# A change to a kernel

A Trainium2 kernel in raw Bass. Each change is traced through the code before it is run; then its result is given, and at the end why.

## The inputs

The reference program's inputs, by name, type and shape:

~~~text
x: float32 [16, 128, 128]
ctx_1024: float32 [16, 128, 128]
fside_BxSx4_0: float32 [16, 128, 4]
mask_Bx1x1xS2_ik0: int32 [16, 1, 1, 128]
g_xattn: float32 [2]
g_ffn: float32 [2]
L0_xattn_Wq: float32 [1024, 128]
L0_xattn_bq: float32 [1024]
L0_xattn_Wk: float32 [1024, 128]
L0_xattn_bk: float32 [1024]
L0_xattn_Wv: float32 [1024, 128]
L0_xattn_bv: float32 [1024]
L0_xattn_Wo: float32 [128, 1024]
L0_xattn_bo: float32 [128]
L0_xattn_Wg: float32 [16, 8]
L0_xattn_bg: float32 [16]
L0_ffn_router_prob: float32 [4, 256, 4]
L0_ffn_norm_w: float32 [128]
L0_ffn_norm_b: float32 [128]
L0_ffn_q_w: float32 [128, 128]
L0_ffn_q_b: float32 [128]
L0_ffn_k_w: float32 [128, 128]
L0_ffn_k_b: float32 [128]
L0_ffn_v_w: float32 [128, 128]
L0_ffn_v_b: float32 [128]
L0_ffn_o_w: float32 [128, 128]
L0_ffn_o_b: float32 [128]
L1_xattn_Wq: float32 [128, 128]
L1_xattn_bq: float32 [128]
L1_xattn_Wk: float32 [128, 128]
L1_xattn_bk: float32 [128]
L1_xattn_Wv: float32 [128, 128]
L1_xattn_bv: float32 [128]
L1_xattn_Wo: float32 [128, 128]
L1_xattn_bo: float32 [128]
L1_xattn_rel_emb: float32 [257, 16]
L1_ffn_router_w: float32 [8, 128]
L1_ffn_router_b: float32 [8]
L1_ffn_W: float32 [8, 128, 256]
L1_ffn_V: float32 [8, 128, 256]
L1_ffn_W_out: float32 [8, 256, 128]
~~~

## The kernel

This version passes the check below. Parts that the changes do not touch are left out, as marked.

~~~python
import math
from contextlib import ExitStack
import numpy as np
import concourse.bass as bass
from concourse import mybir
F32 = mybir.dt.float32
I32 = mybir.dt.int32
U32 = mybir.dt.uint32
ALU = mybir.AluOpType
ACT = mybir.ActivationFunctionType
AX = mybir.AxisListType
B, S, D = 16, 128, 128
NH, DK = 16, 64
PAIRS = NH * DK // 128
NF, NPF = 8, 16
NC = S // NPF
EPS = 1e-5
GMIN = 1e-6
NEG = -1e30
# ... lines 20 to 26 left out
ROW = D + 3
LAST = B - 1
# ... lines 29 to 32 left out
def over_batches(eng, body, tail=1, head=1):
    for b in range(2 * head):
        body(b, b % 2, b, b // 2)
    with eng.Fori(head, B // 2 - tail) as it:
        body(it * 2, 0, None, it)
        body(it * 2 + 1, 1, None, it)
    for b in range(B - 2 * tail, B):
        body(b, b % 2, b, b // 2)
# ... lines 41 to 43 left out
        self.NS = slots
        self.dh = width
        self.nested = nested
# ... lines 47 to 58 left out
        self.s_qke = sem(f"s_qke_{name}")
# ... lines 60 to 62 left out
        self.s_Ve = sem(f"s_Ve_{name}")
# ... lines 64 to 67 left out
        self.s_h = sem(f"s_h_{name}")
        self.s_rs = sem(f"s_rs_{name}")
        self.s_rsr = sem(f"s_rsr_{name}")
        self.s_x = sem(f"s_x_{name}")
        self.s_w = sem(f"s_w_{name}")
        self.s_cst = sem(f"s_cst_{name}")
# ... lines 74 to 95 left out
def build_program(nc, A, out, stop=99):
    ctx = ExitStack()
    with ctx:
# ... lines 99 to 109 left out
        X = sb("X", [128, B, D])
        ident = sb("ident", [128, 128])
        gates = sb("gates", [128, 4])
# ... lines 113 to 130 left out
        Gc = [sb(f"Gc{i}", [128, NC, S]) for i in range(2)]
# ... lines 132 to 135 left out
        bq = sb("bq", [128, PAIRS])
# ... lines 137 to 146 left out
        hS = [sb(f"hS{i}", [128, 128]) for i in range(2)]
# ... lines 148 to 165 left out
        s_qk = sem("s_qk"); s_qke = sem("s_qke"); s_ke = sem("s_ke"); s_G = sem("s_G"); s_Ge = sem("s_Ge")
        s_V = sem("s_V"); s_Ve = sem("s_Ve"); s_st = sem("s_st"); s_mv = sem("s_mv"); s_var = sem("s_var")
        s_rstd = sem("s_rstd"); s_h = sem("s_h"); s_ctx = [sem("s_ctx0"), sem("s_ctx1")]
        s_rs = sem("s_rs")
        s_gd = [sem("s_gd0"), sem("s_gd1")]
        s_x1 = sem("s_x1")
        s_out = sem("s_out")
        NEST, REL = Stage(sem, "nest", 2, 16, True), Stage(sem, "rel", 4, 8, False)
# ... lines 174 to 177 left out
        def unit(i, shape):
            v = Eflat[:, 2048 * i:2048 * i + shape[0] * shape[1]]
            return v.rearrange("p (a m) -> p a m", a=shape[0])
# ... lines 181 to 187 stand in the diff
            st.hm = sb(f"hm_{n}", [128, heads])
        BM = [unit(2 + i, [NH, 128]) for i in range(2)]
        bias1 = unit(4, [NH, 128])
        mneg = unit(5, [B, 128])
        mrow = unit(6, [B, 128])
        valid = sb("valid", [128, B])
# ... lines 194 to 199 left out
        gob = valM[:, 12, :]
        gwide = valM[:, 13, :]
        nwT = sb("nwT", [128, 128]); nbT = sb("nbT", [128, 128])
        nwb = sb("nwb", [128, 2])
        wideT = sb("wideT", [128, 128])
        wide = sb("wide", [128, 128])
        xg = nc.dram_tensor("slot_rows", (SLOTS, ROW), F32).ap()
        blank = sb("blank", [128, ROW])
        Rows = Eflat[:, 6 * 2048:6 * 2048 + B * ROW].rearrange("p (n r) -> p n r", n=B)
# ... lines 209 to 218 left out
        base = tile(1)[:, 32:40]
# ... lines 220 to 229 left out
        token = tile(7)[:, 0:B]
        owner = tile(7)[:, B:2 * B]
        ustrict, ones = valM[:, 14, :], valM[:, 15, :]
# ... lines 233 to 238 left out
        m_w = sem("m_w"); m_st = sem("m_st"); m_mv = sem("m_mv"); m_rstd = sem("m_rstd"); m_h = sem("m_h")
# ... lines 240 to 248 left out
        GD = 16 * 8
        block = ctx.enter_context(nc.Block())
        def vjob(b, i):
            return 2 + i if isinstance(b, int) and b < 0 else b * 5 + (6 + i)
        def xrow(n):
# ... lines 254 to 260 stand in the diff
                pool.wait_ge(s_var, n + 1)
                nc.gpsimd.tensor_tensor(r[:, par:par + 1], r[:, par:par + 1], mhalf[:], ALU.pow).then_inc(s_rstd, 1)
            def residual(n, par):
                pool.wait_ge(st.s_tx, n + 1)
                nc.gpsimd.tensor_tensor(tmpx, tmpx, gob, ALU.add).then_inc(st.s_res, 1)
                pool.wait_ge(st.s_res, n * 2 + 1)
                nc.gpsimd.tensor_tensor(xrow(n), xrow(n), tmpx, ALU.add).then_inc(st.s_res, 1)
            def norm_bias(n, par):
                pool.wait_ge(st.s_Ve, st.job_of_h(n) + 1)
# ... lines 270 to 275 stand in the diff
                                        st.hm[:].unsqueeze(2).to_broadcast([128, heads, 128]), ALU.mult).then_inc(st.s_kz, 1)
            def bias(n, par):
# ... lines 278 to 294 stand in the diff
            else:
                for n in range(3):
                    std(n, n % 2, *std1)
                bias(0, 0)
                keys(0, 0)
            def body(b, par, known, it):
# ... lines 301 to 322 left out
                        route_scatter(pool, m_place)
            if st.nested:
                over_batches(pool, body, 2)
# ... lines 326 to 332 stand in the diff
                nc.scalar.activation(q2[par], bA[:, 0:128], ACT.Identity, bias=st.bq[:], scale=scale)
# ... lines 334 to 341 stand in the diff
                    b = b - 1
                u = b * st.NS + g
                act.wait_ge(st.s_T, u + 1)
                wait(act, st.s_Of, u - 1)
                nc.scalar.copy(PT[g % 2][:].rearrange("p j q -> p (j q)"), bP2[g % 2][:, :]).then_inc(st.s_Te, 1)
            def gated(n, par):
# ... lines 348 to 359 stand in the diff
                    at = st.at(g, par)
                    act.wait_ge(st.s_mx, u + 1)
                    if st.nested:
# ... lines 363 to 373 left out
                    m_score = None if st.nested else route_steps(par, known, it)[1]
                    if m_score is not None and g == 1:
                        route_row(act, m_score)
                    if st.nested and g == 0 and (known is None or known + 3 <= LAST):
# ... lines 378 to 406 stand in the diff
                V_.memset(spare[:, par:par + 1], 0.0)
                V_.bn_aggr(out2[:, par, :], six[:, par, :]).then_inc(s_mv, 1)
            def stats1(n, par):
                stats(n, par, xrow(n), st6, mv, st.s_st, st.s_mv)
            def norm1(n, par, dst, s_done):
                dve.wait_ge(st.s_rstd, n + 1)
                V_.tensor_scalar(dst, xrow(n), mv[:, par, 0:1], rstd[:, par:par + 1], ALU.subtract,
                                 ALU.mult).then_inc(s_done, 1)
            def inner_stats(n, par):
                if not isinstance(n, int) or n >= 2:
                    dve.wait_ge(st.s_tx, n - 1)
                norm1(n, par, h1[par], st.s_h1)
                dve.wait_ge(st.s_h1, n + 1)
                stats(n, par, h1[par], st62, mv2, st.s_st2, st.s_mv2)
            def inner_norm(n, par):
                dve.wait_ge(st.s_rstd2, n + 1)
                if not isinstance(n, int) or n >= 2:
                    dve.wait_ge(st.s_V, st.job_of_h(n - 2) + 1)
                V_.tensor_scalar(hS[par][:], h1[par], mv2[:, par, 0:1], rstd2[:, par:par + 1], ALU.subtract,
                                 ALU.mult).then_inc(st.s_h, 1)
            def evict_h(n, par, job):
                dve.wait_ge(st.s_V, job + 1)
                if not st.nested:
                    V_.tensor_copy(hTs[par][:], bV[:, 0:128]).then_inc(st.s_Ve, 1)
                    return
                V_.tensor_tensor(hTs[par][:], bV[:, 0:128], nwT[:], ALU.mult).then_inc(st.s_Ve, 1)
            def evict_v(par, job):
                dve.wait_ge(st.s_V, job + 1)
                V_.tensor_tensor(V2[par], bV[:, 0:128], st.bv[:], ALU.add).then_inc(st.s_Ve, 1)
            def evict_o(b, g, par):
# ... lines 437 to 441 left out
                dve.wait_ge(st.s_Of, b * NS + (g + 1))
                dve.wait_ge(st.s_rs, b * NS + (g + 1))
                w = 4 * st.dh
                V_.tensor_tensor(O2[:, w * g:w * g + w].rearrange("p (j d) -> p j d", j=4),
                                 bO[:, 0:w].rearrange("p (j d) -> p j d", j=4),
                                 rs[:, at, :].unsqueeze(2).to_broadcast([128, 4, st.dh]), ALU.mult).then_inc(st.s_Oe, 1)
            def evict_ot(n):
                dve.wait_ge(st.s_ot, n + 1)
                V_.tensor_copy(OT2, bY1[:, 0:128]).then_inc(st.s_ote, 1)
            def evict_y(n):
                dve.wait_ge(st.s_y, n + 1)
                if st.nested:
                    if not isinstance(n, int) or n >= 1:
                        dve.wait_ge(st.s_x, n)
                    V_.tensor_tensor(tmpy, bY1[:, 0:128], gwide, ALU.mult).then_inc(st.s_ye, 1)
                    dve.wait_ge(st.s_res, n * 2 + 2)
                    dve.wait_ge(st.s_ye, n + 1)
                    V_.tensor_tensor(xrow(n), xrow(n), tmpy, ALU.add).then_inc(st.s_x, 1)
                else:
# ... lines 461 to 463 left out
                    V_.tensor_tensor(xrow(n), xrow(n), st.bo[:], ALU.add).then_inc(st.s_x, 1)
            def invert(b, g, par):
# ... lines 466 to 470 left out
                dve.wait_ge(st.s_exp, b * NS + (g + 1))
                V_.reciprocal(rs[:, at, :], sums[:, at, :]).then_inc(st.s_rsr, 1)
                dve.wait_ge(st.s_rsr, b * NS + (g + 1))
                if st.nested:
                    reach = wide[:].rearrange("p (h d) -> p h d", d=st.dh)[:, 4 * g:4 * g + 4, 0]
                    V_.tensor_tensor(rs[:, at, :], rs[:, at, :], reach, ALU.mult).then_inc(st.s_rs, 1)
# ... lines 477 to 499 stand in the diff
                src = bS[g % 2][:, :].rearrange("p (j k) -> p j k", j=4)
                if not st.nested:
# ... lines 502 to 504 left out
                    V_.tensor_tensor(P4[g][:], src, BM[par][:, 4 * g:4 * g + 4, :], ALU.add).then_inc(st.s_add, 1)
                    dve.wait_ge(st.s_add, u + 1)
# ... lines 507 to 513 stand in the diff
                if st.nested:
                    if known not in (0, 1):
                        evict_o(b, -3, par)
                    top(b, 1, par)
                    if not first:
                        invert(b, -1, par)
                    if known not in (0, 1):
                        evict_ot(b - 2)
                    if three:
# ... lines 523 to 528 stand in the diff
                        evict_h(b + 2, par, st.job_of_h(b + 2))
                    if one:
                        top(b + 1, 0, 1 - par)
                    invert(b, 0, par)
                    if known not in (0, 1):
                        evict_y(b - 2)
                    if four:
# ... lines 536 to 541 stand in the diff
                    if g == 3 and not first:
                        evict_ot(b - 1)
                    if not (first and g < 3):
                        evict_o(b, g - 3, par)
# ... lines 546 to 565 left out
                    if m_place is not None and g == 0:
                        route_count(dve, m_place)
                    if m_place is not None and g == 1:
                        route_slots(dve, m_place)
                    if g == 3 and not first:
# ... lines 571 to 602 stand in the diff
            def job_h(n, par, job):
                pe.wait_ge(st.s_h, n + 1)
                wait(pe, st.s_Ve, job)
                nc.tensor.transpose(bV[:, 0:128], hS[par][:], ident[:]).then_inc(st.s_V, 1)
            def source(par):
                return hTs[par] if st.nested else ctxS[par]
            def job_v(n, par, job):
                wait(pe, st.s_Ve, job)
                mm(bV[:, 0:128], source(par)[:], st.W[2][:]).then_inc(st.s_V, 1)
            def job_qk(n, par, hjob, half):
                if st.nested:
                    pe.wait_ge(st.s_hb, n + 1)
                else:
                    pe.wait_ge(st.s_Ve, hjob + 1)
                if not st.nested:
                    pe.wait_ge(st.s_ctx[par], (half + 1) * 16)
                wait(pe, st.s_qke, n)
                mm(bA[:, 0:128], st.W[0][:], hTs[par][:])
                mm(bA[:, 128:256], st.W[1][:], source(par)[:]).then_inc(st.s_qk, 1)
            def job_s(b, g, par):
                u = b * NS + g
                if g == 0:
                    pe.wait_ge(st.s_kz, b + 1)
                wait(pe, st.s_exp if st.nested else st.s_add, u - 1)
                mm(bS[g % 2][:, :], q2[par], st.KZ[par][:, 4 * g:4 * g + 4, :].rearrange("p h k -> p (h k)")
                   ).then_inc(st.s_S, 1)
            def job_t(b, g, par):
# ... lines 630 to 639 left out
            def job_pv(b, g, par):
# ... lines 641 to 644 left out
                pe.wait_ge(st.s_Te, b * NS + (g + 1))
                wait(pe, st.s_Oe, b * NS + g)
                if g == 0:
                    pe.wait_ge(st.s_Ve, st.job_of_v(b) + 1)
# ... lines 649 to 652 left out
            def job_ot(n):
                pe.wait_ge(st.s_Oe, n * NS + NS)
                wait(pe, st.s_ye, n)
                nc.tensor.transpose(bY1[:, 0:128], O2, ident[:]).then_inc(st.s_ot, 1)
# ... lines 657 to 671 stand in the diff
                if st.nested:
                    job_s(b, 1, par)
                    if not first:
                        job_t(b, -1, par)
                    if known not in (0, 1):
                        job_ot(b - 2)
                    if not first:
# ... lines 679 to 684 stand in the diff
                    if known not in (0, 1):
                        job_y(b - 2)
                    if not first:
                        job_pv(b, -1, par)
                    if one:
# ... lines 690 to 695 stand in the diff
                    if one or g < 3:
                        job_s(*after(st, b, g, par, it)[:3])
                    if not (first and g == 0):
# ... lines 699 to 715 left out
                    if g == 1 and one:
                        job_v(b + 1, 1 - par, st.job_of_v(b + 1))
                    if g == 2 and two:
# ... lines 719 to 737 stand in the diff
            return due(3, it - 1), due(4, it - 2), due(5, it - 2), due(6, it - 3)
        def rows(m):
            return bass.ds(m * 2, 2)
# ... lines 741 to 745 left out
        def route_norm(dve, m):
            dve.wait_ge(m_rstd, m + 1)
            wait(dve, m_row, m)
            for j in range(2):
                nc.vector.tensor_scalar(hN[:, j, :], xrow(m * 2 + j), mv_r[:, j, 0:1], rstd_r[:, j:j + 1], ALU.subtract,
                                        ALU.mult).then_inc(m_h, 1)
        def route_evict(dve, m):
            dve.wait_ge(m_T, m + 1)
            nc.vector.tensor_copy(hR.rearrange("p n d -> p (n d)"), bA[:, 0:256]).then_inc(m_Te, 1)
        def route_scores(dve, m):
            dve.wait_ge(m_L, m + 1)
            nc.vector.tensor_tensor(scores, bA[:, 0:16].rearrange("p (n e) -> p n e", n=2),
                                    rb.unsqueeze(1).to_broadcast([128, 2, NE]), ALU.add).then_inc(m_Le, 1)
        def route_choose(dve, m):
# ... lines 760 to 776 left out
        def route_count(dve, m):
            V_ = nc.vector
            def then(ins, i):
                ins.then_inc(m_co, 1)
                dve.wait_ge(m_co, m * 6 + (i + 1))
            dve.wait_ge(m_pre, m + 1)
            then(V_.tensor_tensor(pos, bV[:, 0:16].rearrange("p (n e) -> p n e", n=2),
                                  base.unsqueeze(1).to_broadcast([128, 2, NE]), ALU.add), 0)
            V_.tensor_tensor(base, base, bV[:, 16:24], ALU.add).then_inc(m_pos, 1)
        def route_slots(dve, m):
# ... lines 787 to 801 left out
        def route_scatter(pool, m):
# ... lines 803 to 806 left out
            for n in (2 * m, 2 * m + 1):
                for k in range(2):
                    nc.gpsimd.indirect_dma_start(
                        out=xg, out_offset=bass.IndirectOffsetOnAxis(ap=slot_u[:, n, k:k + 1], axis=0),
                        in_=Rows[:, n, :], in_offset=None, bounds_check=SLOTS - 1, oob_is_err=False).then_inc(m_put, 16)
        def route_row(act, m):
            act.wait_ge(m_h, m * 2 + 2)
            nc.scalar.copy(Rows[:, rows(m), 0:D], hN).then_inc(m_row, 1)
        def route_transpose(pe, m, qk):
            pe.wait_ge(m_h, m * 2 + 2)
            pe.wait_ge(REL.s_qke, qk)
            wait(pe, m_Le, m)
            nc.tensor.transpose(bA[:, 0:128], hN[:, 0, :], ident[:])
            nc.tensor.transpose(bA[:, 128:256], hN[:, 1, :], ident[:]).then_inc(m_T, 1)
        def route_logits(pe, m):
            pe.wait_ge(m_Te, m + 1)
            nc.tensor.matmul(bA[:, 0:8], hR[:, 0, :], rwT, start=True, stop=True)
            nc.tensor.matmul(bA[:, 8:16], hR[:, 1, :], rwT, start=True, stop=True).then_inc(m_L, 1)
        def route_prefix(pe, m, jobs):
            pe.wait_ge(m_cnt, m + 1)
            pe.wait_ge(REL.s_Ve, jobs)
# ... lines 828 to 833 left out
            mm(2, ones, 1, start=False).then_inc(m_pre, 1)
        def experts_sp(sp):
            sp.wait_ge(REL.s_x, B)
            sp.dma_start(out.rearrange("b t d -> t b d"), X[:]).then_inc(s_out, 16)
# ... lines 838 to 943 left out
        def _(sp):
# ... lines 945 to 970 left out
            def spread(b1, par, known):
                for hg in range(2):
                    wait(sp, s_Ge, b1 * 4 + (2 * hg + 2))
                    wait(sp, s_P, (b1 - 1) * 4)
                    for h in range(8):
                        sp.dma_start(G[par][:, 8 * hg + h, :],
                                     Gc[hg][NPF * h:NPF * h + NPF, :, :].rearrange("n c m -> n (c m)")).then_inc(s_gd[hg], 16)
            load_ctx(0, 0, 0)
            load_ctx(1, 1, 1)
            def body(b, par, known, it):
# ... lines 981 to 984 left out
            sp.wait_ge(s_x1, B)
            sp.wait_ge(s_G, 4 * B)
            sp.dma_start(bias1, A["rel_bias"]).then_inc(REL.s_w, 16)
            sp.dma_start(mrow.bitcast(I32), A["mask"].partition_broadcast(128)).then_inc(REL.s_w, 16)
            if stop >= 4:
                for dst, name in ((We, "W_e"), (Ve, "V_e"), (Wout, "W_out"), (rwT, "rwT"), (ustrict, "ustrict")):
                    sp.dma_start(dst[:] if dst in (We, Ve, Wout) else dst, A[name]).then_inc(m_w, 16)
                sp.dma_start(token.bitcast(I32), A["token"]).then_inc(m_w, 16)
                sp.dma_start(owner, A["owner"].partition_broadcast(128)).then_inc(m_w, 16)
                sp.dma_start(blank[:].bitcast(I32), A["blank"].partition_broadcast(128)).then_inc(m_w, 16)
                for dst, name in ((rb, "rb"), (iota8, "iota8")):
                    sp.dma_start(dst, A[name].partition_broadcast(128)).then_inc(m_w, 16)
                sp.wait_ge(m_w, 16 * 10)
                sp.dma_start(xg.rearrange("(a p) r -> p a r", p=128),
                             blank[:].unsqueeze(1).to_broadcast([128, SLOTS // 128, ROW])).then_inc(m_fill, 16)
            def rel_ctx(n, par, known):
                if known is None or known >= 2:
                    wait(sp, REL.s_V, REL.job_of_v(n - 2) + 1)
                else:
                    sp.wait_ge(s_x1, B)
                sp.dma_start(ctxS[par][:], A["ctxT"][:, bass.ds(n, 1) if not isinstance(n, int) else slice(n, n + 1), :]
                             .rearrange("d a t -> d (a t)")).then_inc(REL.s_ctx[par], 16)
            if stop >= 3:
                rel_ctx(0, 0, 0)
                rel_ctx(1, 1, 1)
                def body(b, par, known, it):
# ... lines 1011 to 1013 left out
            if stop < 4:
                sp.wait_ge([None, s_x1, NEST.s_x, REL.s_x][stop], B)
                sp.dma_start(out.rearrange("b t d -> t b d"), X[:]).then_inc(s_out, 16)
# ... lines 1017 to 1020 left out
        def _(pool):
# ... lines 1022 to 1061 left out
            def body(b, par, known, it):
                if known is None or known + 3 <= LAST:
                    turns(b + 3, 1 - par)
                if known is None or known + 5 <= LAST:
                    relations(b + 5, 1 - par)
                if known is None or known + 3 <= LAST:
# ... lines 1068 to 1076 stand in the diff
        def _(act):
            act.wait_ge(s_ld, 32)
            nc.scalar.activation(gates[:], graw[:], ACT.Tanh).then_inc(s_xb, 1)
# ... lines 1080 to 1095 left out
            def evict_qk(b1, par, g):
                act.wait_ge(s_qk, b1 * 4 + (g + 1))
                for i in range(2):
                    t = 2 * g + i
                    last = nc.scalar.activation(qS[par][:, t, :], bA[:, 128 * i:128 * i + 128], ACT.Identity,
                                                bias=bq[:, t:t + 1], scale=DK ** -0.5)
                last.then_inc(s_qke, 1)
            def evict_g(b1, g):
                hg, half = g // 2, g % 2
                act.wait_ge(s_G, b1 * 4 + (g + 1))
                if not isinstance(b1, int) or b1 > 0:
                    wait(act, s_gd[hg], b1 * GD)
                nc.scalar.activation(Gc[hg][:, 4 * half:4 * half + 4, :].rearrange("p c m -> p (c m)"), bG[:, :],
                                     ACT.Identity, bias=bgp[:, hg:hg + 1]).then_inc(s_Ge, 1)
# ... lines 1110 to 1113 left out
            def body(b, par, known, it):
                for g in range(4):
# ... lines 1116 to 1128 left out
                        sines(b + 2, par)
                    if known is None or known < LAST:
                        evict_g(b + 1, g)
# ... lines 1132 to 1144 stand in the diff
        def _(dve):
            chain = [0]
            def link(ins):
                chain[0] += 1
                ins.then_inc(s_c, 1)
                dve.wait_ge(s_c, chain[0])
# ... lines 1151 to 1225 left out
            def norm(n, par):
# ... lines 1227 to 1229 left out
                V_.tensor_scalar(hS[par][:], xb, mv[:, par, 0:1], rstd[:, par:par + 1], ALU.subtract,
                                 ALU.mult).then_inc(s_h, 1)
            def evict_h(par, job):
                dve.wait_ge(s_V, job + 1)
                V_.tensor_copy(hTs[par][:], bV[:, 0:128]).then_inc(s_Ve, 1)
            def evict_v(par, g, job):
                dve.wait_ge(s_V, job + 1)
                V_.tensor_tensor(Vs[par][:, 256 * g:256 * g + 256], bV[:, 0:256], bvb[:, 256 * g:256 * g + 256],
                                 ALU.add).then_inc(s_Ve, 1)
            def evict_k(b1, par, g):
                dve.wait_ge(s_qke, b1 * 4 + (g + 1))
# ... lines 1241 to 1245 left out
                last.then_inc(s_ke, 1)
            def evict_o(b, g):
                while g < 0:
                    g += 4
                    b = b - 1
                dve.wait_ge(s_Of, b * 4 + (g + 1))
                dve.wait_ge(s_rs, b * 4 + (g + 1))
                V_.tensor_tensor(Os[:, 4 * g:4 * g + 4, :], bO[:, 0:256].rearrange("p (j d) -> p j d", j=4),
                                 rs[:, g, :].unsqueeze(2).to_broadcast([128, 4, DK]), ALU.mult).then_inc(s_Oe, 1)
            def evict_ot(n, half):
                dve.wait_ge(s_ot, n * 2 + (half + 1))
                V_.tensor_copy(OTs[:, 4 * half:4 * half + 4, :].rearrange("p t q -> p (t q)"), bY1[:, :]).then_inc(s_ote, 1)
            def evict_y(n):
                dve.wait_ge(s_y, n + 1)
                V_.scalar_tensor_tensor(xrow(n), bY1[:, 0:128], gates[:, 0:1], xrow(n), ALU.mult, ALU.add).then_inc(s_ye, 1)
                dve.wait_ge(s_ye, n + 1)
                V_.tensor_tensor(xrow(n), xrow(n), bob[:], ALU.add).then_inc(s_x1, 1)
# ... lines 1263 to 1275 left out
            def top(b, g):
                u = b * 4 + g
                dve.wait_ge(s_S, u + 1)
                wait(dve, s_exp, u - 1)
                V_.tensor_reduce(nmx[:, g % 2, :], bS[g % 2][:, :].rearrange("p (j k) -> p j k", j=4), AX.X,
                                 ALU.max, negate=True).then_inc(s_mx, 1)
            top(0, 0)
            def body(b, par, known, it):
                for g in range(4):
# ... lines 1285 to 1301 left out
                    if g % 2 == 0:
                        dve.wait_ge(s_gd[g // 2], (b + 1) * GD)
# ... lines 1304 to 1318 left out
                    if g == 0 and four:
                        magnitude(b + 4, par)
                    if g == 1 and four:
# ... lines 1322 to 1329 stand in the diff
            evict_y(B - 2)
            evict_o(B, -3)
            evict_o(B, -2)
            evict_o(B, -1)
            evict_ot(LAST, 0)
# ... lines 1335 to 1343 stand in the diff
        def _(pe):
            M = nc.tensor.matmul
            def mm(o, l, r, start=True, stop=True):
                return M(o, l, r, start=start, stop=stop)
            def job_h(n, par, job):
                pe.wait_ge(s_h, n + 1)
                wait(pe, s_Ve, job)
                nc.tensor.transpose(bV[:, 0:128], hS[par][:], ident[:]).then_inc(s_V, 1)
            def job_v(n, par, g, job, half):
                if g == 0:
                    pe.wait_ge(s_ctx[par], (half + 1) * 16)
                wait(pe, s_Ve, job)
                mm(bV[:, 0:256], ctxS[par][:], WvT[:, 256 * g:256 * g + 256]).then_inc(s_V, 1)
            def job_qk(n, par, g, hjob, half):
                if g == 0:
                    pe.wait_ge(s_Ve, hjob + 1)
                    pe.wait_ge(s_ctx[par], (half + 1) * 16)
                wait(pe, s_ke, n * 4 + g)
# ... lines 1362 to 1368 left out
            def job_g(n, par, g):
                if g == 0:
                    pe.wait_ge(s_sin, n + 1)
                wait(pe, s_Ge, n * 4 + g)
# ... lines 1373 to 1375 left out
            def job_t(b, g):
# ... lines 1377 to 1385 left out
            def job_pv(b, g, par):
# ... lines 1387 to 1392 left out
                if g == 0:
                    wait(pe, s_Ve, vjob(b - 1, 3) + 1)
# ... lines 1395 to 1398 left out
            def job_ot(n, half):
# ... lines 1400 to 1409 left out
            def job_y(n):
                pe.wait_ge(s_ote, n * 2 + 2)
                for t in range(PAIRS):
                    last = mm(bY1[:, 0:128], OTs[:, t, :], WoT[:, t, :], start=t == 0, stop=t == PAIRS - 1)
                last.then_inc(s_y, 1)
            def job_s(b, g, par):
                u = b * 4 + g
                pe.wait_ge(s_ke, u + 1)
# ... lines 1418 to 1432 left out
            def body(b, par, known, it):
                first = known == 0
                more = known is None or known < LAST
                for g in range(4):
# ... lines 1437 to 1450 left out
                    if more:
                        job_v(b + 1, 1 - par, g, vjob(b, g), it + par)
                    if not (first and g < 2):
# ... lines 1454 to 1461 stand in the diff
            job_pv(B, -2, 0)
            job_pv(B, -1, 0)
            job_ot(LAST, 0)
# ... lines 1465 to 1473 stand in the diff
         "WoT", "bq", "bk", "bv", "bo", "rel_bias", "mask", "norm_wb", "wide", "wideT"]
NAMES += ["W_e", "V_e", "W_out", "rwT", "ustrict", "rb", "iota8", "token", "owner", "blank"]
NAMES += [f"{x}_{n}" for n in ("nest", "rel") for x in ("Wq", "Wk", "Wv", "Wo", "bq", "bk", "hm", "bv", "bo")]
# ... lines 1477 to 1542 left out
~~~

## The check

Each version is built for the chip and then run in the instruction-level simulator with its race detector on. The run must end, and the outputs must be finite and agree with the reference within bounds. A version can fail by a data race, a semaphore race, a deadlock, NaN or inf, wrong values, a read of memory that it has not written, or a refusal by the build. The simulator fills memory that was never written with NaN and refuses most reads of bytes that still belong to an earlier tile.

## Change 1, to the kernel above

~~~diff
--- before.py
+++ after.py
@@ -181,7 +181,7 @@
         for st in (NEST, REL):
             n = st.name
             heads = 4 * st.NS
-            st.KZ = [unit(i, [heads, 128]) for i in range(2)]
+            st.KZ = ([Gc[i][:] for i in range(2)] if st.nested else [unit(i, [heads, 128]) for i in range(2)])
             st.W = [sb(f"W{x}_{n}", [128, 128]) for x in "qkvo"]
             st.bq, st.bk = sb(f"bq_{n}", [128, 1]), sb(f"bk_{n}", [128, 1])
             st.bv, st.bo = sb(f"bv_{n}", [128, 128]), sb(f"bo_{n}", [128, 128])
@@ -254,7 +254,7 @@
             return X[:, bass.ds(n, 1), :].rearrange("p a d -> p (a d)")
         def after(st, b, g, par, it):
             return (b, g + 1, par, it) if g < st.NS - 1 else (b + 1, 0, 1 - par, it + par)
-        def small_pool(pool, st, before):
+        def small_pool(pool, st):
             def std(n, par, s_mv, s_var, s_rstd, mvt, r):
                 pool.wait_ge(s_mv, n + 1)
                 nc.gpsimd.tensor_tensor(r[:, par:par + 1], mvt[:, par, 1:2], epst[:], ALU.add).then_inc(s_var, 1)
@@ -270,6 +270,8 @@
                 nc.gpsimd.tensor_tensor(hTs[par][:], hTs[par][:], nbT[:], ALU.add).then_inc(st.s_hb, 1)
             def keys(n, par):
                 pool.wait_ge(st.s_qke, n + 1)
+                if st.nested and isinstance(n, int) and n < 2:
+                    pool.wait_ge(s_gd[n], B * GD)
                 wait(pool, st.s_S, (n - 1) * st.NS)
                 heads = 4 * st.NS
                 nc.gpsimd.tensor_tensor(st.KZ[par], k2[par].unsqueeze(1).to_broadcast([128, heads, 128]),
@@ -278,17 +280,19 @@
                 wait(pool, st.s_add, (n - 1) * st.NS)
                 nc.gpsimd.tensor_tensor(BM[par], bias1, mneg[:, bass.ds(n, 1), :].to_broadcast([128, NH, 128]),
                                         ALU.add).then_inc(st.s_bm, 1)
-            pool.wait_ge(before, B)
             pool.wait_ge(st.s_cst, 1)
             std1 = (st.s_mv, st.s_var, st.s_rstd, mv, rstd)
             if st.nested:
                 std2 = (st.s_mv2, st.s_var2, st.s_rstd2, mv2, rstd2)
-                for n in range(3):
-                    std(n, n % 2, *std1)
-                    std(n, n % 2, *std2)
-                    residual(n, n % 2)
-                    if n < 2:
-                        norm_bias(n, n)
+                for n in range(2):
+                    std(n, n, *std1)
+                    std(n, n, *std2)
+                    residual(n, n)
+                std(2, 0, *std1)
+                norm_bias(0, 0)
+                std(2, 0, *std2)
+                norm_bias(1, 1)
+                residual(2, 0)
                 std(3, 1, *std1)
                 std(3, 1, *std2)
                 keys(0, 0)
@@ -326,7 +330,7 @@
             else:
                 for b in range(B):
                     body(b, b % 2, b, b // 2)
-        def small_act(act, st, before):
+        def small_act(act, st):
             def evict_qk(n, par):
                 act.wait_ge(st.s_qk, n + 1)
                 scale = D ** -0.5 if st.nested else st.dh ** -0.5
@@ -334,8 +338,6 @@
                 if not isinstance(n, int) or n >= 2:
                     act.wait_ge(st.s_kz, n - 1)
                 nc.scalar.activation(k2[par], bA[:, 128:256], ACT.Identity, bias=st.bk[:]).then_inc(st.s_qke, 1)
-            act.wait_ge(before, B)
-            act.wait_ge(st.s_cst, 1)
             def evict_t(b, g):
                 while g < 0:
                     g += st.NS
@@ -348,12 +350,16 @@
                 act.wait_ge(st.s_h1, n + 1)
                 wait(act, st.s_res, n * 2)
                 nc.scalar.activation(tmpx, h1[par], ACT.Identity, scale=gates[:, 1:2]).then_inc(st.s_tx, 1)
-            if st.nested:
-                for n in range(3):
-                    gated(n, n % 2)
-            evict_qk(0, 0)
-            if st.nested:
-                evict_qk(1, 1)
+            def start(step):
+                if st.nested and step == 3:
+                    act.wait_ge(st.s_cst, 1)
+                    gated(0, 0)
+                elif st.nested and step == 4:
+                    gated(1, 1)
+                elif st.nested and step == 6:
+                    gated(2, 0)
+                elif st.nested and step == 7:
+                    evict_qk(0, 0)
             def body(b, par, known, it):
                 for g in range(st.NS):
                     u = b * st.NS + g
@@ -378,29 +384,36 @@
                         gated(b + 3, 1 - par)
                     if st.nested and g == 1 and (known is None or known + 2 <= LAST):
                         evict_qk(b + 2, par)
-            over_batches(act, body, 2, 1 if st.nested else 3)
-            evict_t(B, -1)
-        def small_dve(dve, st, before, link):
+            def run(follow=None):
+                if st.nested:
+                    evict_qk(1, 1)
+                else:
+                    act.wait_ge(st.s_cst, 1)
+                    evict_qk(0, 0)
+                over_batches(act, body, 2, 1 if st.nested else 3)
+                evict_t(B, -1)
+            return start, run
+        def small_dve(dve, st, link, follow=None):
             V_ = nc.vector
             NS = st.NS
-            dve.wait_ge(before, B)
-            dve.wait_ge(st.s_w, 16 * (12 if st.nested else 11))
-            link(V_.tensor_scalar(st.bq[:], st.bq[:], D ** -0.5 if st.nested else st.dh ** -0.5, None, ALU.mult))
-            if st.nested:
-                link(V_.tensor_scalar(nwT[:], wideT[:], nwb[:, 0:1], None, ALU.mult))
-                link(V_.tensor_scalar(nbT[:], wideT[:], nwb[:, 1:2], None, ALU.mult))
-                link(V_.tensor_scalar(gwide, wide[:], gates[:, 1:2], None, ALU.mult))
-                V_.tensor_tensor(gob, gwide, st.bo[:], ALU.mult).then_inc(st.s_cst, 1)
-            else:
-                link(V_.tensor_scalar(st.bo[:], st.bo[:], gates[:, 2:3], None, ALU.mult))
-                link(V_.tensor_scalar(mneg, mrow.bitcast(I32), 0, NEG, ALU.is_equal, ALU.mult))
-                link(V_.tensor_reduce(valid[:], mneg, AX.X, ALU.max))
-                V_.tensor_scalar(valid[:], valid[:], 0.5 * NEG, None, ALU.is_gt).then_inc(st.s_cst, 1)
-                if stop >= 4:
-                    dve.wait_ge(m_w, 16 * 10)
-                    V_.tensor_copy(Rows[:, :, D + 2].bitcast(U32), token.bitcast(U32))
-                    V_.memset(base, 0.0)
-                    link(V_.memset(ones, 1.0))
+            def constants():
+                dve.wait_ge(st.s_w, 16 * (12 if st.nested else 11))
+                link(V_.tensor_scalar(st.bq[:], st.bq[:], D ** -0.5 if st.nested else st.dh ** -0.5, None, ALU.mult))
+                if st.nested:
+                    link(V_.tensor_scalar(nwT[:], wideT[:], nwb[:, 0:1], None, ALU.mult))
+                    link(V_.tensor_scalar(nbT[:], wideT[:], nwb[:, 1:2], None, ALU.mult))
+                    link(V_.tensor_scalar(gwide, wide[:], gates[:, 1:2], None, ALU.mult))
+                    V_.tensor_tensor(gob, gwide, st.bo[:], ALU.mult).then_inc(st.s_cst, 1)
+                else:
+                    link(V_.tensor_scalar(st.bo[:], st.bo[:], gates[:, 2:3], None, ALU.mult))
+                    link(V_.tensor_scalar(mneg, mrow.bitcast(I32), 0, NEG, ALU.is_equal, ALU.mult))
+                    link(V_.tensor_reduce(valid[:], mneg, AX.X, ALU.max))
+                    V_.tensor_scalar(valid[:], valid[:], 0.5 * NEG, None, ALU.is_gt).then_inc(st.s_cst, 1)
+                    if stop >= 4:
+                        dve.wait_ge(m_w, 16 * 10)
+                        V_.tensor_copy(Rows[:, :, D + 2].bitcast(U32), token.bitcast(U32))
+                        V_.memset(base, 0.0)
+                        link(V_.memset(ones, 1.0))
             def stats(n, par, src, six, out2, s_st, s_mv):
                 V_.bn_stats(six[:, par, :], src).then_inc(s_st, 1)
                 dve.wait_ge(s_st, n + 1)
@@ -477,23 +490,44 @@
                 else:
                     V_.tensor_tensor(rs[:, at, :], rs[:, at, :], valid[:, bass.ds(b, 1)].to_broadcast([128, 4]),
                                      ALU.mult).then_inc(st.s_rs, 1)
-            if st.nested:
-                for n in range(3):
-                    stats1(n, n % 2)
-                    inner_stats(n, n % 2)
-                    inner_norm(n, n % 2)
-                    if n < 2:
-                        evict_h(n, n, n)
-                stats1(3, 1)
-                inner_stats(3, 1)
-            else:
-                for n in range(3):
-                    stats1(n, n % 2)
-                    if n < 2:
-                        norm1(n, n % 2, hS[n % 2][:], st.s_h)
-                evict_h(0, 0, 0)
-                evict_h(1, 1, 1)
-            evict_v(0, 2)
+            def start(step):
+                if st.nested:
+                    if step == 0:
+                        constants()
+                    elif step == 1:
+                        stats1(0, 0)
+                    elif step == 2:
+                        inner_stats(0, 0)
+                        stats1(1, 1)
+                    elif step == 3:
+                        inner_norm(0, 0)
+                        inner_stats(1, 1)
+                    elif step == 4:
+                        inner_norm(1, 1)
+                        stats1(2, 0)
+                    elif step == 5:
+                        evict_h(0, 0, 0)
+                        inner_stats(2, 0)
+                    elif step == 6:
+                        evict_h(1, 1, 1)
+                        inner_norm(2, 0)
+                        stats1(3, 1)
+                    elif step == 7:
+                        inner_stats(3, 1)
+                elif step == 2:
+                    constants()
+                elif step == 4:
+                    stats1(0, 0)
+                    stats1(1, 1)
+                elif step == 6:
+                    norm1(0, 0, hS[0][:], st.s_h)
+                    norm1(1, 1, hS[1][:], st.s_h)
+                elif step == 7:
+                    stats1(2, 0)
+                elif step == 8:
+                    evict_h(0, 0, 0)
+                elif step == 9:
+                    evict_h(1, 1, 1)
             def top(b, g, par):
                 u = b * NS + g
                 dve.wait_ge(st.s_S, u + 1)
@@ -507,7 +541,6 @@
                     src = P4[g][:]
                 wait(dve, st.s_exp, u - 1)
                 V_.tensor_reduce(nmx[:, g % 2, :], src, AX.X, ALU.max, negate=True).then_inc(st.s_mx, 1)
-            top(0, 0, 0)
             def body(b, par, known, it):
                 first = known == 0
                 one, two, three, four = (known is None or known + n <= LAST for n in (1, 2, 3, 4))
@@ -523,6 +556,8 @@
                         inner_norm(b + 3, 1 - par)
                     if four:
                         stats1(b + 4, par)
+                    if known is not None and known >= B - 4 and follow is not None:
+                        follow(2 * (known - (B - 4)))
                     if not first:
                         evict_o(b, -2, par)
                     if two:
@@ -536,6 +571,8 @@
                         inner_stats(b + 4, par)
                     if one:
                         evict_v(1 - par, st.job_of_v(b + 1))
+                    if known is not None and known >= B - 4 and follow is not None:
+                        follow(2 * (known - (B - 4)) + 1)
                     return
                 m_stats, m_score, m_choose, m_place = route_steps(par, known, it)
                 for g in range(NS):
@@ -571,32 +608,40 @@
                         evict_y(b - 1)
                     if m_score is not None and g == 3:
                         route_scores(dve, m_score)
-            over_batches(dve, body, 2, 1 if st.nested else 3)
-            invert(B, -1, 0)
-            if NS == 4:
-                evict_o(B, -3, 0)
-                if stop >= 4:
-                    route_norm(dve, 6)
-                    route_count(dve, 5)
-                    route_slots(dve, 5)
-                evict_o(B, -2, 0)
-                if stop >= 4:
-                    route_evict(dve, 6)
-                evict_o(B, -1, 0)
-                evict_ot(LAST)
-                if stop >= 4:
-                    route_scores(dve, 6)
-                    route_choose(dve, 6)
-                evict_y(LAST)
-            else:
-                evict_o(B, -3, 0)
-                evict_ot(B - 2)
-                evict_o(B, -2, 0)
-                evict_o(B, -1, 0)
-                evict_y(B - 2)
-                evict_ot(LAST)
-                evict_y(LAST)
-        def small_pe(pe, st, before):
+            def run():
+                evict_v(0, 2)
+                top(0, 0, 0)
+                over_batches(dve, body, 2, 1 if st.nested else 3)
+                invert(B, -1, 0)
+                if NS == 4:
+                    evict_o(B, -3, 0)
+                    if stop >= 4:
+                        route_norm(dve, 6)
+                        route_count(dve, 5)
+                        route_slots(dve, 5)
+                    evict_o(B, -2, 0)
+                    if stop >= 4:
+                        route_evict(dve, 6)
+                    evict_o(B, -1, 0)
+                    evict_ot(LAST)
+                    if stop >= 4:
+                        route_scores(dve, 6)
+                        route_choose(dve, 6)
+                    evict_y(LAST)
+                else:
+                    evict_o(B, -3, 0)
+                    if follow is not None:
+                        follow(8)
+                    evict_ot(B - 2)
+                    evict_o(B, -2, 0)
+                    if follow is not None:
+                        follow(9)
+                    evict_o(B, -1, 0)
+                    evict_y(B - 2)
+                    evict_ot(LAST)
+                    evict_y(LAST)
+            return start, run
+        def small_pe(pe, st, before, follow=None):
             NS = st.NS
             def mm(o, l, r, start=True, stop=True):
                 return nc.tensor.matmul(o, l, r, start=start, stop=stop)
@@ -657,15 +702,29 @@
             def job_y(n):
                 pe.wait_ge(st.s_ote, n + 1)
                 mm(bY1[:, 0:128], OT2, st.W[3][:]).then_inc(st.s_y, 1)
-            pe.wait_ge(before, B)
-            pe.wait_ge(st.s_cst, 1)
-            job_h(0, 0, 0)
-            job_h(1, 1, 1)
-            job_qk(0, 0, 0, 0)
-            if st.nested:
-                job_qk(1, 1, 1, 0)
-            job_v(0, 0, 2)
-            job_s(0, 0, 0)
+            def start(step):
+                if st.nested:
+                    if step == 4:
+                        pe.wait_ge(s_Ve, vjob(B - 3, 4) + 5)
+                        pe.wait_ge(s_Ge, 4 * B)
+                        job_h(0, 0, 0)
+                    elif step == 5:
+                        job_h(1, 1, 1)
+                    elif step == 6:
+                        pe.wait_ge(s_ke, 4 * B)
+                        job_qk(0, 0, 0, 0)
+                    elif step == 7:
+                        job_v(0, 0, 2)
+                        job_qk(1, 1, 1, 0)
+                elif step == 7:
+                    pe.wait_ge(NEST.s_Ve, 2 * B)
+                    pe.wait_ge(NEST.s_qke, B)
+                    job_h(0, 0, 0)
+                elif step == 8:
+                    job_h(1, 1, 1)
+                elif step == 9:
+                    job_qk(0, 0, 0, 0)
+                    job_v(0, 0, 2)
             def body(b, par, known, it):
                 first = known == 0
                 one, two = (known is None or known + n <= LAST for n in (1, 2))
@@ -679,6 +738,8 @@
                         job_pv(b, -2, par)
                     if two:
                         job_h(b + 2, par, st.job_of_h(b + 2))
+                    if known is not None and known >= B - 4 and follow is not None:
+                        follow(2 * (known - (B - 4)))
                     if one:
                         job_s(b + 1, 0, 1 - par)
                     job_t(b, 0, par)
@@ -690,6 +751,8 @@
                         job_v(b + 1, 1 - par, st.job_of_v(b + 1))
                     if two:
                         job_qk(b + 2, par, st.job_of_h(b + 2), 0)
+                    if known is not None and known >= B - 4 and follow is not None:
+                        follow(2 * (known - (B - 4)) + 1)
                     return
                 _, m_score, m_choose, m_place = route_steps(par, known, it)
                 for g in range(NS):
@@ -719,19 +782,27 @@
                         job_h(b + 2, par, st.job_of_h(b + 2))
                     if m_choose is not None and g == 3:
                         route_prefix(pe, m_choose, st.job_of_h(b + 2) + 1 if two else 2 * B)
-            over_batches(pe, body, 2, 1 if st.nested else 3)
-            job_t(B, -1, 0)
-            if NS == 2:
-                job_ot(B - 2)
-            job_pv(B, -2, 0)
-            job_pv(B, -1, 0)
-            if NS == 2:
-                job_y(B - 2)
-            if NS == 4 and stop >= 4:
-                route_transpose(pe, 6, B)
-                route_logits(pe, 6)
-            job_ot(LAST)
-            job_y(LAST)
+            def run():
+                job_s(0, 0, 0)
+                pe.wait_ge(before, B)
+                over_batches(pe, body, 2, 1 if st.nested else 3)
+                job_t(B, -1, 0)
+                if NS == 2:
+                    job_ot(B - 2)
+                    if follow is not None:
+                        follow(8)
+                job_pv(B, -2, 0)
+                job_pv(B, -1, 0)
+                if NS == 2:
+                    job_y(B - 2)
+                    if follow is not None:
+                        follow(9)
+                if NS == 4 and stop >= 4:
+                    route_transpose(pe, 6, B)
+                    route_logits(pe, 6)
+                job_ot(LAST)
+                job_y(LAST)
+            return start, run
         def route_steps(par, known, it):
             def due(since, m):
                 return m if stop >= 4 and par == since % 2 and (known is None or known >= since) else None
@@ -1068,9 +1139,9 @@
                     prep(b + 3, 1 - par)
             over_batches(pool, body, 3)
             if stop >= 2:
-                small_pool(pool, NEST, s_x1)
+                small_pool(pool, NEST)
             if stop >= 3:
-                small_pool(pool, REL, NEST.s_x)
+                small_pool(pool, REL)
             if stop >= 4:
                 experts_pool(pool)
         @block.scalar
@@ -1132,13 +1203,16 @@
                         evict_qk(b + 1, 1 - par, g)
                     if g == 3 and (known is None or known + 4 <= LAST):
                         logs(b + 4, par)
+                    if known is not None and known >= B - 2:
+                        start_nest(4 * (known - (B - 2)) + g)
+            start_nest, run_nest = small_act(act, NEST)
             over_batches(act, body, 3)
             act.wait_ge(s_T, 4 * B)
             nc.scalar.copy(PT[1][:].rearrange("p j q -> p (j q)"), bP[:, :]).then_inc(s_Te, 1)
             if stop >= 2:
-                small_act(act, NEST, s_x1)
+                run_nest()
             if stop >= 3:
-                small_act(act, REL, NEST.s_x)
+                small_act(act, REL)[1]()
             if stop >= 4:
                 experts_act(act)
         @block.vector
@@ -1322,8 +1396,12 @@
                         bound(b + 4, par)
                     if g in (2, 3) and three:
                         turns_off(b + 3, 1 - par, g - 2)
+                    if known is not None and known >= B - 2:
+                        start_nest(4 * (known - (B - 2)) + g)
                 if known is None or known + 2 <= LAST:
                     evict_h(par, vjob(b, 4))
+            start_rel, run_rel = small_dve(dve, REL, link)
+            start_nest, run_nest = small_dve(dve, NEST, link, start_rel)
             over_batches(dve, body, 3)
             dve.wait_ge(s_P, 4 * B)
             V_.reciprocal(rs[:, 3, :], sums[:, 3, :]).then_inc(s_rs, 1)
@@ -1335,9 +1413,9 @@
             evict_ot(LAST, 1)
             evict_y(LAST)
             if stop >= 2:
-                small_dve(dve, NEST, s_x1, link)
+                run_nest()
             if stop >= 3:
-                small_dve(dve, REL, NEST.s_x, link)
+                run_rel()
             if stop >= 4:
                 experts_dve(dve, link)
         @block.tensor
@@ -1454,8 +1532,12 @@
                         job_pv(b, g - 2, par)
                     if g == 2 and not first:
                         job_ot(b - 1, 0)
+                    if known is not None and known >= B - 2:
+                        start_nest(4 * (known - (B - 2)) + g)
                 if known is None or known + 2 <= LAST:
                     job_h(b + 2, par, vjob(b, 4))
+            start_rel, run_rel = small_pe(pe, REL, NEST.s_x)
+            start_nest, run_nest = small_pe(pe, NEST, s_x1, start_rel)
             over_batches(pe, body, 3)
             job_t(B, -1)
             job_y(B - 2)
@@ -1465,9 +1547,9 @@
             job_ot(LAST, 1)
             job_y(LAST)
             if stop >= 2:
-                small_pe(pe, NEST, s_x1)
+                run_nest()
             if stop >= 3:
-                small_pe(pe, REL, NEST.s_x)
+                run_rel()
             if stop >= 4:
                 experts_pe(pe)
 NAMES = ["x", "ctxT", "ident", "gates", "box_pn", "box_row", "phase", "wg", "delta", "bg", "WqT", "WkT", "WvT",
~~~

### Trace

1. The diff in order.
   - `st.KZ` for NEST moves from `unit(0/1)` of Eflat to `Gc[0/1]`.
   - `small_pool` loses `wait_ge(before, B)`. `keys` gains a wait on `s_gd[n]` for n < 2. The three-trip prologue is reordered.
   - `small_act`, `small_dve` and `small_pe` become `start(step)` plus `run()`. The `before` waits go, except one in PE's `run` after `job_s(0,0,0)`.
   - NEST steps 0..7 sit at the ends of slots g of stage-1 batches 14 and 15. REL steps 0..9 sit in NEST batches 12..15 and the tail, through `follow`.
   - PE gains waits on `s_Ve`, `s_Ge`, `s_ke`, `NEST.s_Ve` and `NEST.s_qke`.

2. KZ in Gc. `Gc` is [128, NC=8, 128] and NEST needs `heads = 8`, so the shapes agree; Pool writes SBUF, which is legal. Can a spread DMA still be reading? Each batch adds 8 × 16 = 128 = GD to each `s_gd[hg]`, so B*GD = 2048 is the full total. The full count proves all the DMAs landed, whatever their order. ACT's last `evict_g` precedes those DMAs by `wait(sp, s_Ge, ...)`. Closed for n = 0, and for n = 1 if it is called with a Python integer; that call is in left-out lines, but NEST's `over_batches` keeps b = 0 and 1 static.

3. Are `known` and the steps static? Stage 1 uses tail 3: Fori(1,5) covers b = 2..9, and 10..15 are static. `4*(known-14)+g` gives 0..7. NEST uses tail 2: Fori(1,6) covers 2..11, and 12..15 are static. `2*(known-12)` and +1 give 0..7, then 8 and 9 in the tail. The `chain` count of `link` follows emission order because these constants are all in static code.

4. DVE lost the wait on `s_x1`. Does `stats1(0,0)` read `xrow(0)` too early? The row's last add was issued many batches before. Step 0's `link` calls wait on `s_c` of later DVE instructions, and VectorE is a strict FIFO per the Trainium skill (page "TensorE: Matmul & The Clock Gate"). Rows 0..3 were finished before batch 14. Pool reaches row 0 through `s_tx`, `s_h1`, then DVE. Ordered.

5. Bank of bV. `vjob(13,4)+5` = 75 + 5 = 80. Jobs: 2 + 4 + 14×5 + 4 = 80, so this is every stage-1 eviction. The last PE user is `job_v(15, .., 3)` in body 14, ahead of step 4. bA: `s_ke` ≥ 64 is all the K evictions, each after `s_qke`, so ACT's reads are covered. `s_Ge` ≥ 64 is the last `evict_g`, in ACT body 14. All three totals are reachable.

6. hS and hTs. Stage 1 transposes hS[0] for batch 14 at the end of body 12 and hS[1] for 15 at the end of 13; DVE's `evict_h` waited for both. NEST writes hS from step 3. hTs[1] is last read by `job_qk(15)` in PE body 14; NEST's `evict_h(1,1,1)` waits on a PE transpose issued after it. Closed.

7. NEST prologue for a cycle, engine by engine.
   - Step 2: `inner_stats(0)` needs `s_rstd` 1; Pool gives it after step 1.
   - Step 3: `inner_stats(1)` needs `s_rstd` 2. Pool first does `residual(0)`, needing `s_tx` 1, from ACT step 3, which needs `s_h1` 1 of DVE step 2. No cycle.
   - Step 4: `inner_norm(1)` needs `s_rstd2` 2, before `residual(1)` in Pool. `stats1(2,0)` follows.
   - Step 5: `evict_h(0)` needs PE step 4. `inner_stats(2)` needs `s_tx` 1 and `s_rstd` 3; Pool must pass `residual(1)`, fed by ACT step 4.
   - Pool `norm_bias(0)` needs `s_Ve` 1 (DVE step 5), and then comes std2(2).
   - Step 6: `evict_h(1)` needs PE step 5, whose `wait(pe, s_Ve, 1)` is met by DVE step 5. `inner_norm(2)` needs `s_rstd2` 3, which Pool issues before `norm_bias(1)`.
   - Step 7: `s_rstd` 4 lies behind `residual(2)`, fed by ACT step 6: `s_h1` 3, `s_res` 4. PE `job_qk(1)` needs `s_hb` 2 and `s_qke` 1; ACT step 7 supplies the latter from PE step 6.
   The old Pool order, with `residual(2)` before any bias, would have needed another placement; the new order fits.

8. Could the host loop itself close a cycle? DVE at the end of (14,3) needs ACT at the end of (14,3). ACT there needs `s_mx` and PE results. PE's visible work at g is `job_pv(b, g-2)`, and the DVE tail begins with `evict_o(B,-3)`, so evictions trail by three slots and lie in DVE's slot before `start_nest`. The complete bodies are left out, but nothing printed points forward.

9. h1, mv and rstd reuse. `inner_stats(2)` overwrites h1[0] after `s_tx` 1, so `gated(0)` is done. `inner_stats(3)` waits for `s_tx` 2. Pool reads mv[0] before `s_rstd` 1, and DVE overwrites it at step 4, after that wait. `tmpx` is guarded by `s_res` ≥ 2n.

10. ACT `evict_qk(0,0)` at step 7 writes q2[0] and k2[0]; `evict_qk(1,1)` stays until after `s_T` ≥ 64. The aliases of q2, k2, h1, tmpx and valM are in left-out lines. Delaying parity 1 agrees with parity 0 being idle in batch 15, but it proves nothing about valM, whose slices 12 and 13 (`gob`, `gwide`) are now written in batch 14.

11. Weights: `NEST.s_w` ≥ 192 is now needed before `s_x1` reaches B. After `sp.wait_ge(s_x1, B)` the printed SP loads are for REL and routing only, so no printed NEST load sits behind that wait. Had one done so, it would hang; the loads are in left-out lines.

12. REL `start`. Constants in NEST body 13 need `REL.s_w` 176 and `m_w` 160, both fed after `s_x1`, which precedes NEST `over_batches` on DVE. mv is free: NEST's `stats1(15)` and `norm1(15)` are in body 11. REL `stats1(0)` and `stats1(1)` are in body 14 and `norm1` in 15. Pool gets to REL std after `keys(15)`, needed anyway by `job_s(15,0)` in PE body 14. hS was last transposed in bodies 12 and 13.
   bV: `NEST.s_Ve` ≥ 32 is 16 h + 16 v, complete in DVE body 14. bA: `s_qke` ≥ 16.

13. REL tail. PE `follow(8)` needs `REL.s_Ve` 1; DVE gives it after `evict_o(B,-3)`, whose PV (14, slot 1) is in PE body 15. PE `follow(9)` needs `REL.s_Ve` 2; DVE has `evict_h(1)` after `evict_o(B,-2)`, needing `job_pv(B,-2)`, which PE issued earlier. `job_ot(14)` needs `s_Oe` 30, which is `evict_o(B,-3)`. No cycle.

14. REL hazards after the lost waits. ACT's write of k2[0] follows `s_qk` 1 from PE, which had waited for `s_kz` in `job_s(14,0)`, so Pool's read is covered. REL `job_s(0,0,0)` follows NEST `job_y(LAST)`, which depends on all exps, so bS[0] is free. REL KZ and BM in Eflat come after `s_cst`, which follows the mask DMA gated by `s_x1` ≥ B. `base` in `tile(1)` and `ones` in valM 15 are set early; the aliases are left out.

15. Weighing: every printed count matches a total, and each removed wait is replaced by a chain. The riskiest new access is Pool's write of KZ into Gc, closed by `pool.wait_ge(s_gd[n], B * GD)`. Among what remains is an unseen alias of valM, h1 or `tile(1)`, which could show as a data race. The forecast is a pass.

Verdict before the run: it passes the check (chance of passing: 70 in 100).

### Result

The version passed the check.

## Why change 1 passed

A near version deadlocked:

~~~text
DeadlockException: Deadlock detected!
simulate(): machine quiescent with 14 timeline(s) still parked — deadlock:
  Core 0: DVE waits for PE, PE waits for DVE.
  The program has branches, so an instruction said to be still to come may never run.
  Core 0: DVE is stuck at I-4382 (TensorCopy, kernel.py:463): s_ot_nest (Sem159) is 14 and must be >= 15. PE I-7547 (Matmult, kernel.py:696) would add 1, but comes 7 instructions after I-7538, where PE is stuck; 1 more instruction would add to it.
  Core 0: PE is stuck at I-7538 (Matmult, kernel.py:646): s_Ve_rel (Sem203) is 0 and must be 
~~~

From that version to this one:

~~~diff
--- before.py
+++ after.py
@@ -525,4 +525,8 @@
                 elif step == 7:
                     stats1(2, 0)
+                elif step == 8:
+                    evict_h(0, 0, 0)
+                elif step == 9:
+                    evict_h(1, 1, 1)
             def top(b, g, par):
                 u = b * NS + g
@@ -606,7 +610,4 @@
                         route_scores(dve, m_score)
             def run():
-                if not st.nested:
-                    evict_h(0, 0, 0)
-                    evict_h(1, 1, 1)
                 evict_v(0, 2)
                 top(0, 0, 0)
@@ -630,6 +631,10 @@
                 else:
                     evict_o(B, -3, 0)
+                    if follow is not None:
+                        follow(8)
                     evict_ot(B - 2)
                     evict_o(B, -2, 0)
+                    if follow is not None:
+                        follow(9)
                     evict_o(B, -1, 0)
                     evict_y(B - 2)
@@ -716,5 +721,9 @@
                     pe.wait_ge(NEST.s_qke, B)
                     job_h(0, 0, 0)
+                elif step == 8:
                     job_h(1, 1, 1)
+                elif step == 9:
+                    job_qk(0, 0, 0, 0)
+                    job_v(0, 0, 2)
             def body(b, par, known, it):
                 first = known == 0
@@ -775,7 +784,4 @@
                         route_prefix(pe, m_choose, st.job_of_h(b + 2) + 1 if two else 2 * B)
             def run():
-                if not st.nested:
-                    job_qk(0, 0, 0, 0)
-                    job_v(0, 0, 2)
                 job_s(0, 0, 0)
                 pe.wait_ge(before, B)
@@ -784,8 +790,12 @@
                 if NS == 2:
                     job_ot(B - 2)
+                    if follow is not None:
+                        follow(8)
                 job_pv(B, -2, 0)
                 job_pv(B, -1, 0)
                 if NS == 2:
                     job_y(B - 2)
+                    if follow is not None:
+                        follow(9)
                 if NS == 4 and stop >= 4:
                     route_transpose(pe, 6, B)
~~~

The easiest place to break is the NEST tail, where REL's first jobs are placed among NEST's last ones on both PE and DVE.

PE `follow(8)` runs `job_h(1, 1, 1)`, whose `wait(pe, st.s_Ve, job)` needs REL `s_Ve` 1. DVE supplies it with `evict_h(0, 0, 0)` at its own `follow(8)`, ahead of `evict_ot(B - 2)`. That eviction needs PE step 7 and NEST `s_Of` 30, both of which PE issues earlier. At `follow(9)`, `job_v(0, 0, 2)` needs `s_Ve` 2. DVE gives it after `evict_o(B, -2, 0)`, fed by `job_pv(B, -2, 0)`, which stands before that point on PE.

The near version kept both `job_h` calls in step 7 but both `evict_h` calls in DVE's `run()`. PE therefore stopped in body 15 with `s_Ve_rel` at 0, likely at `job_h(1, 1, 1)` (the message is cut off). `job_ot(14)` was still behind it, while DVE waited for `s_ot_nest` 15 in `evict_ot(14)`, ahead of the REL evictions.

The rule comes from code and message: each engine issues in order, so a wait must not sit ahead of the work its supplier needs.

On a chip. No chip run of this version is shown, and a pass in the simulator leaves that open.

The trace in hindsight. Step 13 decided it, and its counts of 1, 2 and 30 hold. The near run confirms this was the live risk.

Step 7 is false where it says "with `residual(2)` before any bias": the old loop ran `norm_bias(0, 0)` right after `residual(0)`, before `std(1)`. In the new schedule that would hold `s_rstd` 2 behind an eviction at step 5 (not run).

Step 8 is false in "the DVE tail begins with `evict_o(B,-3)`": the reciprocal and `evict_y(B - 2)` precede it.

Steps 2, 4, 6, 8, 10, 11, 12 and 14 lean partly on left-out lines. The pass settles the doubts about aliases and weight loads for the simulator only.

To carry over. When one phase's first jobs are interleaved into another's tail on two engines, check for each moved wait that the supplying engine's increment stands before any wait on work that the first engine issues later.
